# A change to a kernel

A Trainium2 kernel in raw Bass. Each change is traced through the code before it is run; then its result is given, and at the end why.

## The inputs

The reference program's inputs, by name, type and shape:

~~~text
x: float32 [8, 512, 1024]
ctx_2048: float32 [8, 512, 1024]
g_xattn: float32 [1]
g_ffn: float32 [1]
L0_xattn_time_decay: float32 [1024]
L0_xattn_time_first: float32 [1024]
L0_ffn_conv_w: float32 [1024, 2]
L0_ffn_Wq: float32 [1024, 512]
L0_ffn_Wk: float32 [1024, 512]
L0_ffn_Wv: float32 [1024, 1024]
L0_ffn_Wg: float32 [1024, 1024]
L0_ffn_router_w: float32 [16, 64, 2]
L0_ffn_Wout: float32 [1024, 1024]
~~~

## The kernel

This version passes the check below. Parts that the changes do not touch are left out, as marked.

~~~python
from contextlib import ExitStack
import concourse.bass as bass
from concourse import mybir
F32 = mybir.dt.float32
F16 = mybir.dt.float16
BF16 = mybir.dt.bfloat16
ALU = mybir.AluOpType
ACT = mybir.ActivationFunctionType
AX_X = mybir.AxisListType.X
AMAX = bass.bass_isa.ReduceOp.max
P = 128
NB = 8
TT = P // NB
SEG = TT + 1
C = 1024
KC = C // P
SQ = 32
CB = C // SQ
BB = SQ // TT
HALF = C // 2
H = 16
DK = 32
DV = 64
HG = 4
NG = H // HG
EPS = 1e-5
SHIFT = 40.0
U_MAX = 87.0
TINY = 1e-30
LN_BOUND = float(C) ** 0.5
HEAD_BOUND = float(DV) ** 0.5
W_TOP = 2.0 ** 14
H_TOP = 2.0 ** 15
G_TOP = 2.0 ** 14
UNITS = ("q", "k", "v0", "v1", "g0", "g1", "o0", "o1")
UQ, UK, UV, UG, UO = 0, 1, 2, 4, 6
def flamingo_layer(nc, x, ctxt, g_xattn, g_ffn, decay_cols, first_cols, conv_cols, w_q, w_k, w_v, w_g,
                   router, w_out, identity, causal, cos_rows, sin_rows, count_rows, head_rows, out):
    T = x.shape[1]
    N = T // TT
    LOOPED = (N - 3) // 3 * 3
    w_src = [w_q, w_k, w_v[:, 0:HALF], w_v[:, HALF:C], w_g[:, 0:HALF], w_g[:, HALF:C],
             w_out[:, 0:HALF], w_out[:, HALF:C]]
    with ExitStack() as ctx:
        def sb(name, shape, dt=F32):
            return ctx.enter_context(nc.sbuf_tensor(name, shape, dt))
        def bank(name):
            return ctx.enter_context(nc.psum_tensor(name, [P, HALF], F32))
        def sem(name):
            return ctx.enter_context(nc.semaphore(name))
        w_hi = sb("w_hi", [P, len(UNITS), KC, HALF], F16)
        w_lo = sb("w_lo", [P, len(UNITS), KC, HALF], F16)
        x_ring = sb("x_ring", [P, 3, C])
# ... lines 54 to 56 left out
        seg = sb("seg", [P, CB * BB * SEG])
        fa = sb("fa", [P, C])
        fb = sb("fb", [P, C])
        h_hi = sb("h_hi", [P, C], F16)
        h_lo = sb("h_lo", [P, C], F16)
# ... lines 62 to 84 left out
        def col(n):
            at[0] += n
            return small[:, at[0] - n:at[0]]
        dk = col(CB)
        eu = col(CB)
        cw0, cw1 = col(KC), col(KC)
        mx = col(len(UNITS) + 1)
        sw = col(len(UNITS) + 1)
        inv = col(len(UNITS))
# ... lines 94 to 108 left out
        ctmp = col(H)
        osum = col(H)
        ossq = col(H)
        ftmp = col(H)
        fac = col(H)
        gmx = col(1)
        grc = col(1)
        gsc = col(1)
        usc = col(2)
        carry_b = sb("carry_b", [P, CB * BB])
        carry_a = sb("carry_a", [P, CB * BB])
        ps_t = (bank("ps_t0"), bank("ps_t1"))
        ps_g = (bank("ps_g0"), bank("ps_g1"))
        ps_s = (bank("ps_s0"), bank("ps_s1"))
        ps_o = (bank("ps_o0"), bank("ps_o1"))
        s_const, s_w = sem("const_loaded"), [sem(f"weight_loaded{n}") for n in range(4)]
        s_x, s_vl, s_store = sem("x_loaded"), sem("v_loaded"), sem("out_stored")
        s_max, s_wsum, s_wall, s_wsc, s_whi, s_wlo = (sem(n) for n in
            ("max_done", "wsum_done", "wbound_all", "wscale_done", "whi_done", "wlo_done"))
        s_router, s_base = sem("router_loaded"), sem("base_done")
        s_ca, s_cv, s_cp = sem("const_act"), sem("const_dve"), sem("const_pool")
        s_xnp = sem("xn_transposed")
        s_ekt, s_evt, s_yt = sem("ek_transposed"), sem("ev_transposed"), sem("y_transposed")
        s_qp, s_kp, s_vp, s_gp, s_up = sem("q_proj"), sem("k_proj"), sem("v_proj"), sem("g_proj"), sem("out_proj")
        s_qtp, s_ktp, s_gtp = sem("q_transposed"), sem("k_transposed"), sem("gated_transposed")
        s_cump, s_sp, s_op = sem("cum_matmul"), sem("scores_matmul"), sem("o_matmul")
        s_bn1, s_ag1, s_rs1, s_nb1, s_e, s_ev = (sem(n) for n in
            ("bn1", "aggr1", "rstd1", "nbias1", "ek_done", "ev_done"))
        s_fda, s_fdb = sem("first_den"), sem("first_num")
        s_sca, s_scb, s_sva, s_svb = sem("scan_den"), sem("scan_num"), sem("save_den"), sem("save_num")
        s_den, s_num, s_rec, s_y, s_x2 = (sem(n) for n in
            ("den_done", "num_done", "recip_done", "y_done", "x2_done"))
        s_bn2, s_ag2, s_rs2, s_nb2, s_xn = (sem(n) for n in
            ("bn2", "aggr2", "rstd2", "nbias2", "xn_done"))
        s_z, s_z2, s_pre, s_h, s_hhi, s_hlo = (sem(n) for n in
# ... lines 144 to 161 left out
        flat = "p u k n -> p (u k n)"
        stage = (w_hi[:, UO:UO + 2, :, :].rearrange(flat).bitcast(F32),
                 w_lo[:, UO:UO + 2, :, :].rearrange(flat).bitcast(F32), work[:, 0, :], work[:, 1, :])
        def wait_lo(eng, u):
            eng.wait_ge(s_wlo, u + 1)
        def unit(w, u):
            return w[:, u, :, :].rearrange("p k n -> p (k n)")
        seg_rows = seg[:, :].rearrange("p (s t) -> p s t", t=SEG)
        def cbt(ap):
            return ap.rearrange("p (c b t) -> p c b t", c=CB, b=BB)
        def per_chunk(cols, lo, hi, n):
            return cols[:, lo:hi].rearrange("p (c o) -> p c o", o=1).to_broadcast([P, hi - lo, n])
        def per_head(cols, lo, hi, n):
            return cols[:, lo:hi].rearrange("p (h o) -> p h o", o=1).to_broadcast([P, hi - lo, n])
        def by_head(ap, d):
            return ap.rearrange("p (h d) -> p h d", d=d)
        def after(eng, s, value):
            if not isinstance(value, int) or value > 0:
                eng.wait_ge(s, value)
        def pipeline(eng, step):
            step(0, 0, True, True, True, False)
            with eng.Fori(1, LOOPED + 1, 3) as i:
                for r in range(3):
                    step(i + r, (1 + r) % 3, True, True, True, True)
            for i in range(LOOPED + 1, N - 2):
                step(i, i % 3, True, True, True, True)
            step(N - 2, (N - 2) % 3, True, True, False, True)
            step(N - 1, (N - 1) % 3, True, False, False, True)
            step(N, N % 3, False, False, False, True)
        def rotate(eng, E, i, half_of_tmp, src, dst, parts, done):
            scratch = tmp[:, half_of_tmp * HALF:(half_of_tmp + 1) * HALF]
# ... lines 193 to 202 left out
            eng.wait_ge(parts, 3 * (i + 1))
            E.tensor_tensor(dst, dst, scratch, ALU.add).then_inc(done, 1)
        @block.sync
        def _(sp):
            def load_x(j, slot):
                sp.dma_start(x_ring[:, slot, :], x[:, bass.ds(j * TT, TT), :]).then_inc(s_x, 16)
            def load_v(j):
                sp.dma_start(vx[:, :], ctxt[:, bass.ds(j * TT, TT), :]).then_inc(s_vl, 16)
            def load_unit(u):
                if u >= 4:
                    sp.wait_ge(s_whi, u - 3)
                    wait_lo(sp, u - 4)
                sp.dma_start(stage[u % 4].rearrange("p (k n) -> p k n", k=KC),
                             w_src[u].rearrange("(k p) n -> p k n", p=P)).then_inc(s_w[u % 4], 16)
            load_x(0, 0)
            load_v(0)
            for dst, src in ((dk, decay_cols), (eu, first_cols), (cw0, conv_cols[0]), (cw1, conv_cols[1]),
                             (ident[:, :], identity), (tg[:, 0:1], g_xattn.to_broadcast([P, 1])),
                             (tg[:, 1:2], g_ffn.to_broadcast([P, 1]))):
                sp.dma_start(dst, src).then_inc(s_const, 16)
            load_unit(0)
            load_unit(1)
            sp.wait_ge(s_x, 16)
            load_x(1, 1)
            load_unit(2)
            load_unit(3)
            for dst, src in ((causal_m[:, :], causal), (cos2[:, :], cos_rows), (sin2[:, :], sin_rows),
                             (cnt_c[:, :], count_rows), (head_m[:, :], head_rows),
                             (router_d[:, :], router[0:1, :].to_broadcast([P, C])),
                             (x_ring[:, 2, :], router[1:2, :].to_broadcast([P, C]))):
                sp.dma_start(dst, src).then_inc(s_router, 16)
            load_unit(4)
            load_unit(5)
            sp.wait_ge(s_xnp, 2)
            load_v(1)
            load_unit(6)
            load_unit(7)
            sp.wait_ge(s_base, 1)
            def step(i, slot, main, nxt, nxt2, prev):
                if prev:
                    after(sp, s_fin, 2 * i)
                    sp.dma_start(out[:, bass.ds((i - 1) * TT, TT), :], x_ring[:, (slot + 2) % 3, :])\
                      .then_inc(s_store, 16)
                if nxt2:
                    after(sp, s_store, 16 * i)
                    load_x(i + 2, (slot + 2) % 3)
                    after(sp, s_xnp, 2 * (i + 2))
                    load_v(i + 2)
            pipeline(sp, step)
            sp.wait_ge(s_store, 16 * N)
        @block.tensor
        def _(pe):
            def transposes(dst, src, s):
                for n in range(4):
                    last = nc.tensor.transpose(dst[:, n * P:(n + 1) * P], src[:, n * P:(n + 1) * P], ident[:, :])
                last.then_inc(s, 1)
            def project(dst, a_hi, a_lo, u, s, part=None):
                for kc in range(KC) if part is None else range(part * KC // 2, (part + 1) * KC // 2):
                    hi, lo = (a[:, kc * P:(kc + 1) * P] for a in (a_hi, a_lo))
                    nc.tensor.matmul(dst[:, :], hi, w_hi[:, u, kc, :], start=(kc == 0), stop=False)
                    nc.tensor.matmul(dst[:, :], hi, w_lo[:, u, kc, :], start=False, stop=False)
                    last = nc.tensor.matmul(dst[:, :], lo, w_hi[:, u, kc, :], start=False, stop=(kc == KC - 1))
                if part != 0:
                    last.then_inc(s, 1)
            def unit_ready(i, u):
                if isinstance(i, int) and i == 0:
                    pe.wait_ge(s_whi, u + 1)
                    wait_lo(pe, u)
            def step(i, slot, main, nxt, nxt2, prev):
                n, p = i + 1, i - 1
                if main:
# ... lines 274 to 314 left out
                if main and prev:
                    sign_sums(i)
                if nxt and not main:
                    xn_transposes(n, p, main, prev)
                if main:
                    for g in range(2):
# ... lines 321 to 325 left out
                        for part in range(2):
# ... lines 327 to 333 left out
                            elif (g, part) != (1, 1):
                                if (g, part) == (0, 1) and not prev:
                                    scores(i, 0)
                                    scores(i, 1)
                                if (g, part) == (0, 1) and nxt:
                                    xn_transposes(n, p, main, prev)
                                values(i, g)
# ... lines 341 to 343 left out
            def sign_sums(i):
                after(pe, s_sgn, i + 1)
                after(pe, s_p, 4 * i)
                nc.tensor.matmul(ps_s[0][:, 0:H], causal_m[:, :], sgn, start=True, stop=True).then_inc(s_cump, 1)
            def xn_transposes(n, p, main, prev):
                for g in range(2):
                    after(pe, s_xn, 2 * n + g + 1)
                    if main:
                        after(pe, (s_qt, s_kt)[g], n)
                    transposes(ps_t[g], vx[:, g * HALF:(g + 1) * HALF], s_xnp)
            def scores(i, g):
                after(pe, s_qb, 4 * i + g + 1)
                after(pe, s_kt, i + 1)
                after(pe, s_p, 4 * i + g - 1)
                if g == 0:
                    after(pe, s_cum, i + 1)
                nc.tensor.matmul(ps_s[g % 2][:, :], k_sb[:, g * P:(g + 1) * P], q_blk[g % 2],
                                 start=True, stop=True).then_inc(s_sp, 1)
            def values(i, g):
                after(pe, s_p, 4 * i + g + 1)
                after(pe, s_sv, i + 1)
                after(pe, s_o, 4 * i + g - 1)
                if g < 2:
                    after(pe, s_gtlo, 2 * i)
                for h in range(HG):
                    last = nc.tensor.matmul(ps_o[g % 2][:, h * P:(h + 1) * P], probs[g % 2][:, h * P:(h + 1) * P],
                                            v2[:, g * HG + h, :, :].rearrange("p s d -> p (s d)"),
                                            start=True, stop=True)
                last.then_inc(s_op, 1)
            pe.wait_ge(s_const, 16 * 7)
            step(-1, 2, False, True, True, False)
            pipeline(pe, step)
        @block.scalar
        def _(act):
            A = nc.scalar.activation
            act.wait_ge(s_const, 16 * 7)
            A(dk, dk, ACT.Exp).then_inc(s_ca, 1)
            act.wait_ge(s_ca, 1)
            A(dk, dk, ACT.Exp, scale=-1.0).then_inc(s_ca, 1)
            act.wait_ge(s_cv, 9)
            A(eu, eu, ACT.Exp).then_inc(s_ca, 1)
            A(tg, tg, ACT.Tanh).then_inc(s_ca, 1)
            A(delta[:, 0:KC], cw0, ACT.Abs).then_inc(s_ca, 1)
            A(sgn[:, 0:KC], cw1, ACT.Abs).then_inc(s_ca, 1)
            def bound_unit(u):
                act.wait_ge(s_w[u % 4], 16 * (u // 4 + 1))
                if u >= UO:
                    wait_lo(act, UG)
                A(unit(w_hi, u).bitcast(BF16), stage[u % 4], ACT.Abs, accum_out=mx[:, u:u + 1]).then_inc(s_wsum, 1)
            def split_unit(u):
                act.wait_ge(s_wsc, u + 1)
                A(unit(w_hi, u), stage[u % 4], ACT.Copy, scale=sw[:, u:u + 1]).then_inc(s_whi, 1)
            def exp_k(j, slot):
                act.wait_ge(s_nb1, j + 1)
                after(act, s_ekt, 2 * j)
                after(act, s_ev, j)
                for g in range(2):
                    part = slice(g * HALF, (g + 1) * HALF)
                    A(ek[:, part], x_ring[:, slot, part], ACT.Exp, scale=rs1, bias=nb1).then_inc(s_e, 1)
            def step(i, slot, main, nxt, nxt2, prev):
                n, p = i + 1, i - 1
                if prev:
                    after(act, s_oc, p + 1)
                    after(act, s_sp, 4 * (p + 1))
                    A(squares, o_sb, ACT.Square).then_inc(s_sq, 1)
                if main:
                    if isinstance(i, int) and i == 0:
                        wait_lo(act, UO)
                        wait_lo(act, UO + 1)
                    act.wait_ge(s_qp, i + 1)
                    after(act, s_qb, 4 * i)
                    A(q_sb, ps_g[0][:, :], ACT.Silu, scale=inv[:, UQ:UQ + 1]).then_inc(s_q, 1)
                    act.wait_ge(s_kp, i + 1)
                    after(act, s_sp, 4 * i)
                    A(k_sb, ps_g[1][:, :], ACT.Copy, scale=inv[:, UK:UK + 1]).then_inc(s_k, 1)
                if main:
                    copy_v(i, 0)
                    act.wait_ge(s_qtp, i + 1)
                    A(q_sb, ps_t[0][:, :], ACT.Copy).then_inc(s_qt, 1)
                    act.wait_ge(s_ktp, i + 1)
                    A(k_sb, ps_t[1][:, :], ACT.Copy).then_inc(s_kt, 1)
                if prev:
                    for g in range(2):
                        act.wait_ge(s_gtp, 2 * p + g + 1)
                        act.wait_ge(s_ss, p + 1)
                        A(gt_hi[:, g * HALF:(g + 1) * HALF], ps_o[g][:, :], ACT.Copy).then_inc(s_gthi, 1)
                if main:
                    copy_v(i, 1)
                    act.wait_ge(s_dl, 2 * (i + 1))
                    after(act, s_cf, i)
                    A(pr, delta, ACT.Abs).then_inc(s_th, 1)
                    act.wait_ge(s_th, 2 * i + 1)
                    A(pr, pr, ACT.Tanh, scale=0.5).then_inc(s_th, 1)
                if main:
                    q_block(i, 0)
                    q_block(i, 1)
                if nxt:
                    normed_x(n, (slot + 1) % 3)
                if main:
                    q_block(i, 2)
                    q_block(i, 3)
                    silu_gate(i, 0)
                if nxt:
                    silu_h(n)
                    split_h(n, 0)
                if main:
                    silu_gate(i, 1)
                if nxt:
                    split_h(n, 1)
                if nxt2:
                    exp_k(i + 2, (slot + 2) % 3)
            def normed_x(n, slot):
                act.wait_ge(s_nb2, n + 1)
                act.wait_ge(s_evt, 2 * (n + 1))
                for g in range(2):
                    part = slice(g * HALF, (g + 1) * HALF)
                    A(vx[:, part], x_ring[:, slot, part], ACT.Identity, scale=rs2, bias=nb2).then_inc(s_xn, 1)
            def silu_h(n):
                act.wait_ge(s_pre, n + 1)
                A(fa[:, :], fa[:, :], ACT.Silu).then_inc(s_h, 1)
            def split_h(n, g):
                act.wait_ge(s_h, n + 1)
                after(act, s_gp, 2 * n)
                A(h_hi[:, g * HALF:(g + 1) * HALF], fa[:, g * HALF:(g + 1) * HALF], ACT.Copy,
                  scale=sw[:, len(UNITS):len(UNITS) + 1]).then_inc(s_hhi, 1)
            def q_block(i, g):
                after(act, s_sp, 4 * i + g - 1)
                if g < 2:
                    after(act, s_up, 2 * i)
                act.wait_ge(s_qt, i + 1)
                for h in range(HG):
                    last = A(q_blk[g % 2][:, h * P:(h + 1) * P], q_sb[:, g * P:(g + 1) * P], ACT.Copy,
                             scale=head_m[:, h:h + 1])
                last.then_inc(s_qb, 1)
            def silu_gate(i, g):
                act.wait_ge(s_gp, 2 * i + g + 1)
                after(act, s_og, i)
                after(act, s_gm, i)
                A(sg[:, g * HALF:(g + 1) * HALF], ps_g[g][:, :], ACT.Silu,
                  scale=inv[:, UG + g:UG + g + 1]).then_inc(s_sg, 1)
            def copy_v(i, g):
                act.wait_ge(s_vp, 2 * i + g + 1)
                after(act, s_op, 4 * i)
                A(v2[:, g * 8:(g + 1) * 8, 0, :], by_head(ps_g[g][:, :], DV), ACT.Copy,
                  scale=inv[:, UV + g:UV + g + 1]).then_inc(s_vc, 1)
            exp_k(0, 0)
            bound_unit(0)
            bound_unit(1)
            split_unit(0)
            bound_unit(2)
            split_unit(1)
            bound_unit(3)
            split_unit(2)
            normed_x(0, 0)
            bound_unit(4)
            split_unit(3)
            silu_h(0)
            split_h(0, 0)
            split_h(0, 1)
            split_unit(4)
            bound_unit(5)
            split_unit(5)
            exp_k(1, 1)
            bound_unit(6)
            split_unit(6)
            split_unit(7)
            pipeline(act, step)
        @block.vector
        def _(dve):
            V = nc.vector
            U = len(UNITS)
            def scale_of(u, top, count):
                dve.wait_ge(s_wall, count)
                V.tensor_scalar(mx[:, u:u + 1], mx[:, u:u + 1], TINY, None, ALU.max).then_inc(s_sm, 1)
                dve.wait_ge(s_sm, 3 * count - 2)
                V.reciprocal(sw[:, u:u + 1], mx[:, u:u + 1]).then_inc(s_sm, 1)
                dve.wait_ge(s_sm, 3 * count - 1)
                V.tensor_scalar(sw[:, u:u + 1], sw[:, u:u + 1], top, None, ALU.mult).then_inc(s_sm, 1)
                dve.wait_ge(s_sm, 3 * count)
            def set_scale(u):
                scale_of(u, W_TOP, u + 2)
                V.tensor_scalar(inv[:, u:u + 1], mx[:, u:u + 1], mx[:, U:U + 1],
                                LN_BOUND / (W_TOP * H_TOP), ALU.mult, ALU.mult).then_inc(s_wsc, 1)
            def lo_unit(u):
                dve.wait_ge(s_whi, u + 1)
                if u >= UO:
                    wait_lo(dve, UG + 1)
                V.scalar_tensor_tensor(unit(w_lo, u), stage[u % 4], sw[:, u:u + 1], unit(w_hi, u),
                                       ALU.mult, ALU.subtract).then_inc(s_wlo, 1)
            def norm_stats(j, src, st, mv, s_bn, s_ag):
                after(dve, s_ag, j)
                for g in range(2):
                    last = V.bn_stats(st[:, 6 * g:6 * g + 6], src[:, g * HALF:(g + 1) * HALF])
                last.then_inc(s_bn, 1)
                dve.wait_ge(s_cv, 8)
                dve.wait_ge(s_bn, j + 1)
                V.bn_aggr(mv, st).then_inc(s_ag, 1)
            def recurrence_terms(n, src, carry, saved, turned, dst, first):
                after(dve, saved, n)
                V.tensor_copy(seg_rows[:, :, 0], carry[:, :]).then_inc(turned, 1)
                V.transpose(seg_rows[:, :, 1:SEG], src).then_inc(turned, 1)
                dve.wait_ge(turned, 2 * (n + 1))
                V.tensor_tensor(cbt(dst), seg_rows[:, :, 1:SEG].rearrange("p (c b) t -> p c b t", b=BB),
                                eu.rearrange("p (c o q) -> p c o q", o=1, q=1).to_broadcast([P, CB, BB, TT]),
                                ALU.mult).then_inc(first, 1)
            def scan(n, first, scanned, carry, saved):
                dve.wait_ge(first, n + 1)
                V.tensor_tensor_scan(seg[:, :], decay[:, :], seg[:, :], 0.0, ALU.mult, ALU.add).then_inc(scanned, 1)
                dve.wait_ge(scanned, n + 1)
                V.tensor_copy(carry[:, :], seg_rows[:, :, TT]).then_inc(saved, 1)
                if isinstance(n, int) and n == 0:
                    V.tensor_copy(seg_rows[:, :, 0], seg_rows[:, :, 1]).then_inc(s_y0, 1)
                    dve.wait_ge(s_y0, 1 if carry is carry_b else 2)
            def add_state(dst, done):
                rows = dst.rearrange("p (s t) -> p s t", t=TT)
                V.tensor_tensor(rows, rows, seg_rows[:, :, 0:TT], ALU.add).then_inc(done, 1)
            def step(i, slot, main, nxt, nxt2, prev):
                n, p = i + 1, i - 1
                o_h = by_head(o_sb, DV)
                if prev:
                    dve.wait_ge(s_o, 4 * (p + 1))
                    after(dve, s_oc, p)
                    V.tensor_reduce(osum, o_h, AX_X, ALU.add).then_inc(s_os, 1)
                    dve.wait_ge(s_os, p + 1)
                    V.tensor_scalar(osum, osum, 1.0 / DV, None, ALU.mult).then_inc(s_os2, 1)
                    dve.wait_ge(s_os2, p + 1)
                    V.tensor_tensor(o_h, o_h, per_head(osum, 0, H, DV), ALU.subtract).then_inc(s_oc, 1)
                if nxt:
                    denominator_terms(n)
                if prev:
                    dve.wait_ge(s_sq, p + 1)
                    V.tensor_reduce(ossq, by_head(squares, DV), AX_X, ALU.add).then_inc(s_ss, 1)
                if nxt:
                    denominator_scan(n)
                if prev:
# ... lines 579 to 584 left out
                if prev:
                    dve.wait_ge(s_f, p + 1)
                    dve.wait_ge(s_og, p + 1)
                    V.tensor_tensor(o_h, o_h, per_head(fac, 0, H, DV), ALU.mult).then_inc(s_gt, 1)
                if nxt:
                    numerator(n)
                if prev:
                    for g in range(2):
                        dve.wait_ge(s_gthi, 2 * p + g + 1)
                        part = slice(g * HALF, (g + 1) * HALF)
                        V.tensor_tensor(gt_lo[:, part], ps_o[g][:, :], gt_hi[:, part], ALU.subtract)\
                         .then_inc(s_gtlo, 1)
                if nxt:
                    recurrence_output(n, 0)
                if nxt:
                    recurrence_output(n, 1)
                if main:
                    for g in range(2):
                        dve.wait_ge(s_vr, 2 * i + g + 1)
                        V.tensor_reduce(delta[:, g * 8:(g + 1) * 8], by_head(tmp[:, g * HALF:(g + 1) * HALF], DV),
                                        AX_X, ALU.add).then_inc(s_dl, 1)
                    dve.wait_ge(s_dl, 2 * (i + 1))
                    after(dve, s_sv, i)
                    V.tensor_scalar(sgn, delta, 0.0, 2.0, ALU.is_ge, ALU.mult).then_inc(s_ob, 1)
                    dve.wait_ge(s_ob, 5 * i + 1)
                    V.tensor_scalar(sgn, sgn, -1.0, None, ALU.add).then_inc(s_sgn, 1)
                if prev:
                    dve.wait_ge(s_us, p + 1)
                    final(p, 0, (slot + 2) % 3)
                if nxt:
                    residual(n, (slot + 1) % 3)
                if main:
                    dve.wait_ge(s_cump, i + 1)
                    after(dve, s_cf, i)
                    V.tensor_tensor(ctmp, ps_s[0][:, 0:H], sgn, ALU.mult).then_inc(s_cum, 1)
                    dve.wait_ge(s_cum, i + 1)
                    V.tensor_scalar(ctmp, ctmp, cnt_c[:, :], None, ALU.add).then_inc(s_pr, 1)
                    dve.wait_ge(s_pr, 3 * i + 1)
                    V.reciprocal(ctmp, ctmp).then_inc(s_pr, 1)
                    dve.wait_ge(s_th, 2 * (i + 1))
                    V.tensor_scalar(pr, pr, 0.5 * DK ** -0.5, 0.5 * DK ** -0.5, ALU.mult, ALU.add).then_inc(s_pr, 1)
                    dve.wait_ge(s_pr, 3 * (i + 1))
                    V.tensor_tensor(coef, pr, ctmp, ALU.mult).then_inc(s_cf, 1)
                if prev:
                    final(p, 1, (slot + 2) % 3)
                if main:
                    mask(i, 0)
                    mask(i, 1)
                if nxt:
                    conv_products(n, 0)
                    conv_products(n, 1)
                if nxt:
                    conv_sum(n)
                if main:
# ... lines 639 to 642 left out
                if nxt2:
                    first_norm(i + 2, (slot + 2) % 3)
                if nxt:
                    h_low(n)
                if main:
                    head_out(i, 2)
                    head_out(i, 3)
            def final(p, g, slot):
                part = slice(g * HALF, (g + 1) * HALF)
                dve.wait_ge(s_up, 2 * p + g + 1)
                V.scalar_tensor_tensor(x_ring[:, slot, part], ps_g[g][:, :], usc[:, g:g + 1], x_ring[:, slot, part],
                                       ALU.mult, ALU.add).then_inc(s_fin, 1)
            def denominator_terms(n):
                dve.wait_ge(s_e, 2 * (n + 1))
                after(dve, s_hlo, 2 * n)
                after(dve, s_pre, n)
                recurrence_terms(n, ek[:, :], carry_b, s_sva, s_ekt, fa[:, :], s_fda)
            def denominator_scan(n):
                scan(n, s_fda, s_sca, carry_b, s_sva)
                add_state(fa[:, :], s_den)
            def numerator(n):
                dve.wait_ge(s_ev, n + 1)
                after(dve, s_yt, n)
                dve.wait_ge(s_den, n + 1)
                recurrence_terms(n, vx[:, :], carry_a, s_svb, s_evt, fb[:, :], s_fdb)
                scan(n, s_fdb, s_scb, carry_a, s_svb)
                add_state(fb[:, :], s_num)
            def recurrence_output(n, g):
                part = slice(g * HALF, (g + 1) * HALF)
                dve.wait_ge(s_den, n + 1)
                V.reciprocal(fa[:, part], fa[:, part]).then_inc(s_rec, 1)
                dve.wait_ge(s_num, n + 1)
                dve.wait_ge(s_rec, 2 * n + g + 1)
                V.tensor_tensor(fb[:, part], fb[:, part], fa[:, part], ALU.mult).then_inc(s_y, 1)
            def residual(n, slot):
                xs = x_ring[:, slot, :]
                dve.wait_ge(s_y, 2 * (n + 1))
                V.transpose(fa[:, :], fb[:, :]).then_inc(s_yt, 1)
                dve.wait_ge(s_yt, n + 1)
                V.scalar_tensor_tensor(xs, fa[:, :], tg[:, 0:1], xs, ALU.mult, ALU.add).then_inc(s_x2, 1)
                dve.wait_ge(s_x2, n + 1)
                norm_stats(n, xs, st2, mv2, s_bn2, s_ag2)
            def conv_sum(n):
                dve.wait_ge(s_z, 2 * (n + 1))
                dve.wait_ge(s_z2, 2 * (n + 1))
                now = fa[:, :].rearrange("p (c n) -> p c n", n=P)[:, :, TT:P]
                past = seg[:, 0:C].rearrange("p (c n) -> p c n", n=P)[:, :, 0:P - TT]
                V.tensor_tensor(now, now, past, ALU.add).then_inc(s_pre, 1)
            def h_low(n):
                for g in range(2):
                    dve.wait_ge(s_hhi, 2 * n + g + 1)
                    part = slice(g * HALF, (g + 1) * HALF)
                    V.scalar_tensor_tensor(h_lo[:, part], fa[:, part], sw[:, U:U + 1], h_hi[:, part],
                                           ALU.mult, ALU.subtract).then_inc(s_hlo, 1)
            def conv_products(n, g):
                dve.wait_ge(s_x2, n + 1)
                dve.wait_ge(s_num, n + 1)
                dve.wait_ge(s_xnp, 2 * n + g + 1)
                V.tensor_tensor(fa[:, g * HALF:(g + 1) * HALF].rearrange("p (c n) -> p c n", n=P),
                                ps_t[g][:, :].rearrange("p (c n) -> p c n", n=P),
                                per_chunk(cw1, 4 * g, 4 * g + 4, P), ALU.mult).then_inc(s_z, 1)
                V.tensor_tensor(seg[:, g * HALF:(g + 1) * HALF].rearrange("p (c n) -> p c n", n=P),
                                ps_t[g][:, :].rearrange("p (c n) -> p c n", n=P),
                                per_chunk(cw0, 4 * g, 4 * g + 4, P), ALU.mult).then_inc(s_z2, 1)
            def mask(i, g):
                dve.wait_ge(s_sp, 4 * i + g + 1)
                after(dve, s_op, 4 * i + g - 1)
                if g < 2:
                    dve.wait_ge(s_ktp, i + 1)
                V.tensor_tensor(probs[g % 2].rearrange("p (h l) -> p h l", h=HG),
                                ps_s[g % 2][:, :].rearrange("p (h l) -> p h l", h=HG),
                                causal_m[:, :].rearrange("p (o l) -> p o l", o=1)
                                .to_broadcast([P, HG, P]), ALU.mult).then_inc(s_p, 1)
            def gate_scale(i):
                dve.wait_ge(s_sg, 2 * (i + 1))
                after(dve, s_us, i)
                V.tensor_reduce(gmx, sg, AX_X, ALU.max, apply_absolute_value=True).then_inc(s_gm, 1)
                dve.wait_ge(s_gm, i + 1)
                V.tensor_scalar(gmx, gmx, TINY, None, ALU.max).then_inc(s_gm2, 1)
                dve.wait_ge(s_gm2, i + 1)
                after(dve, s_gs, i)
# ... lines 724 to 727 left out
                V.tensor_scalar(gsc, grc, G_TOP / HEAD_BOUND, None, ALU.mult).then_inc(s_gs, 1)
            def first_norm(j, slot):
                dve.wait_ge(s_x, 16 * (j + 1))
                norm_stats(j, x_ring[:, slot, :], st1, mv1, s_bn1, s_ag1)
            def head_out(i, g):
                dve.wait_ge(s_op, 4 * i + g + 1)
                after(dve, s_gtp, 2 * i)
                both = ps_o[g % 2][:, :].rearrange("p (h s d) -> p h s d", h=HG, s=2)
                part = by_head(tmp[:, g * HG * DV:(g + 1) * HG * DV], DV)
                V.tensor_tensor(part, both[:, :, 1, :], per_head(sgn, g * HG, (g + 1) * HG, DV), ALU.mult)\
                 .then_inc(s_ob, 1)
                dve.wait_ge(s_ob, 5 * i + g + 2)
                V.tensor_tensor(by_head(o_sb[:, g * HG * DV:(g + 1) * HG * DV], DV), both[:, :, 0, :], part,
                                ALU.add).then_inc(s_o, 1)
            for cols, value in ((nhalf, -0.5), (eps_c, EPS), (dv_c, 1.0 / DV), (shift1, -SHIFT), (shift2, 0.0)):
                V.memset(cols, value).then_inc(s_cv, 1)
            V.memset(carry_a[:, :], 0.0).then_inc(s_cv, 1)
            V.memset(carry_b[:, :], 0.0).then_inc(s_cv, 1)
            V.memset(decay[:, :], 0.0).then_inc(s_cv, 1)
            dve.wait_ge(s_const, 16 * 7)
            V.tensor_scalar(eu, eu, U_MAX, None, ALU.min).then_inc(s_cv, 1)
            first_norm(0, 0)
            dve.wait_ge(s_cv, 9)
            dve.wait_ge(s_ca, 6)
            V.tensor_copy(cbt(decay[:, :])[:, :, :, 1:SEG],
                          dk.rearrange("p (c o q) -> p c o q", o=1, q=1).to_broadcast([P, CB, BB, TT]))\
             .then_inc(s_cv, 1)
            V.tensor_tensor(delta[:, 0:KC], delta[:, 0:KC], sgn[:, 0:KC], ALU.add).then_inc(s_cv, 1)
            dve.wait_ge(s_cv, 11)
            V.tensor_reduce(mx[:, U:U + 1], delta[:, 0:KC], AX_X, ALU.max).then_inc(s_max, 1)
            scale_of(U, H_TOP / LN_BOUND, 1)
            denominator_terms(0)
            denominator_scan(0)
            numerator(0)
            set_scale(0)
            recurrence_output(0, 0)
            recurrence_output(0, 1)
            set_scale(1)
            lo_unit(0)
            residual(0, 0)
            set_scale(2)
            lo_unit(1)
            set_scale(3)
            conv_products(0, 0)
            conv_products(0, 1)
            conv_sum(0)
            first_norm(1, 1)
            set_scale(4)
            lo_unit(2)
            h_low(0)
            lo_unit(3)
            set_scale(5)
            lo_unit(4)
            dve.wait_ge(s_router, 16 * 7)
            V.tensor_tensor(router_d[:, :], router_d[:, :], x_ring[:, 2, :], ALU.subtract).then_inc(s_base, 1)
            dve.wait_ge(s_w[(U - 1) % 4], 32)
            V.tensor_reduce(mx[:, U - 1:U], stage[(U - 1) % 4], AX_X, ALU.max,
                            apply_absolute_value=True).then_inc(s_max, 1)
            set_scale(6)
            set_scale(7)
            lo_unit(5)
            lo_unit(6)
            for g in range(2):
                V.tensor_scalar(base[:, g:g + 1], mx[:, UO + g:UO + g + 1], tg[:, 1:2], 1.0 / W_TOP,
                                ALU.mult, ALU.mult).then_inc(s_base, 1)
            lo_unit(7)
            dve.wait_ge(s_base, 3)
            pipeline(dve, step)
        @block.gpsimd
        def _(pool):
            G = nc.gpsimd
            U = len(UNITS)
            def bound_all(u, s, count):
                pool.wait_ge(s, count)
                G.partition_all_reduce(mx[:, u:u + 1], mx[:, u:u + 1], P, AMAX).then_inc(s_wall, 1)
            def norm_scale(j, mv, ve, rs, nm, nb, shift, s_ag, s_rs, s_nb):
                pool.wait_ge(s_ag, j + 1)
                G.tensor_tensor(ve, mv[:, 1:2], eps_c[:, 0:1], ALU.add).then_inc(s_rs, 1)
                pool.wait_ge(s_rs, 3 * j + 1)
                G.tensor_tensor(rs, ve, nhalf[:, 0:1], ALU.pow).then_inc(s_rs, 1)
                pool.wait_ge(s_rs, 3 * j + 2)
                after(pool, s_nb, j)
                G.tensor_tensor(nm, mv[:, 0:1], rs, ALU.mult).then_inc(s_rs, 1)
                pool.wait_ge(s_rs, 3 * j + 3)
                G.tensor_tensor(nb, shift, nm, ALU.subtract).then_inc(s_nb, 1)
            def first_scale(j):
                norm_scale(j, mv1, ve1, rs1, nm1, nb1, shift1, s_ag1, s_rs1, s_nb1)
            def second_scale(j):
                norm_scale(j, mv2, ve2, rs2, nm2, nb2, shift2, s_ag2, s_rs2, s_nb2)
            def exp_kv(j):
                pool.wait_ge(s_e, 2 * (j + 1))
                pool.wait_ge(s_vl, 16 * (j + 1))
                G.tensor_tensor(vx[:, :], vx[:, :], ek[:, :], ALU.mult).then_inc(s_ev, 1)
            def head_factors(p):
                pool.wait_ge(s_ss, p + 1)
                pool.wait_ge(s_cf, p + 1)
                G.tensor_tensor(ftmp, coef, coef, ALU.mult).then_inc(s_fp, 1)
                pool.wait_ge(s_fp, 6 * p + 1)
                G.tensor_tensor(ftmp, ftmp, ossq, ALU.mult).then_inc(s_fp, 1)
                pool.wait_ge(s_fp, 6 * p + 2)
                G.tensor_tensor(ftmp, ftmp, dv_c, ALU.mult).then_inc(s_fp, 1)
                pool.wait_ge(s_fp, 6 * p + 3)
                G.tensor_tensor(ftmp, ftmp, eps_c, ALU.add).then_inc(s_fp, 1)
                pool.wait_ge(s_fp, 6 * p + 4)
                G.tensor_tensor(fac, ftmp, nhalf, ALU.pow).then_inc(s_fp, 1)
                pool.wait_ge(s_fp, 6 * p + 5)
                G.tensor_tensor(fac, fac, coef, ALU.mult).then_inc(s_fp, 1)
                pool.wait_ge(s_fp, 6 * p + 6)
                pool.wait_ge(s_gs, p + 1)
                G.tensor_tensor(fac, fac, gsc.to_broadcast([P, H]), ALU.mult).then_inc(s_f, 1)
            def step(i, slot, main, nxt, nxt2, prev):
                n, p = i + 1, i - 1
                if prev:
                    head_factors(p)
                    pool.wait_ge(s_sq, p + 1)
                    pool.wait_ge(s_sg, 2 * (p + 1))
                    G.tensor_tensor(o_sb, o_sb, sg, ALU.mult).then_inc(s_og, 1)
                if main:
                    pool.wait_ge(s_k, i + 1)
                    after(pool, s_op, 4 * i)
                    after(pool, s_o, 4 * i)
                    rotate(pool, G, i, 1, k_sb, rot_k, s_r1k, s_rk)
                    pool.wait_ge(s_rk, i + 1)
                    pool.wait_ge(s_rq, i + 1)
                    for g in range(2):
                        pool.wait_ge(s_vc, 2 * i + g + 1)
                        G.tensor_tensor(by_head(tmp[:, g * HALF:(g + 1) * HALF], DV), v2[:, g * 8:(g + 1) * 8, 0, :],
                                        by_head(router_d[:, g * HALF:(g + 1) * HALF], DV), ALU.mult)\
                         .then_inc(s_vr, 1)
                if nxt:
                    second_scale(n)
                if main:
                    pool.wait_ge(s_sgn, i + 1)
                    G.tensor_tensor(v2[:, :, 1, :], v2[:, :, 0, :], per_head(sgn, 0, H, DV), ALU.mult)\
                     .then_inc(s_sv, 1)
                if nxt2:
                    first_scale(i + 2)
                if nxt2:
                    exp_kv(i + 2)
            pool.wait_ge(s_cv, 8)
            first_scale(0)
            bound_all(U, s_max, 1)
            exp_kv(0)
            for u in range(4):
                bound_all(u, s_wsum, u + 1)
            second_scale(0)
            bound_all(4, s_wsum, 5)
            first_scale(1)
            bound_all(5, s_wsum, 6)
            exp_kv(1)
            bound_all(6, s_wsum, 7)
            bound_all(U - 1, s_max, 2)
            pool.wait_ge(s_router, 16 * 7)
            pool.wait_ge(s_base, 1)
            pipeline(pool, step)
_INPUTS = ("x", "ctx_2048", "g_xattn", "g_ffn", "decay", "first", "conv", "wq", "wk", "wv", "wg", "router", "wout",
           "identity", "causal", "cos", "sin", "count", "heads")
def _shape_constants():
    import numpy as np
    f = np.float32
    t, b = np.arange(P) % TT, np.arange(P) // TT
    inv_freq = (f(1.0) / f(10000.0) ** (np.arange(0, DK, 2, dtype=f) / f(DK))).astype(f)
    angle = b.astype(f)[:, None] * inv_freq[None, :]
    cos, sin = np.cos(angle).astype(f), np.sin(angle).astype(f)
    return {
        "identity": np.eye(P, dtype=f),
        "causal": ((t[:, None] == t[None, :]) & (b[:, None] <= b[None, :])).astype(f),
# ... lines 895 to 899 left out
def kernel(**inputs):
# ... lines 901 to 904 left out
    layout = {
        "x": a["x"], "ctx_2048": a["ctx_2048"],
        "g_xattn": a["g_xattn"].reshape(1, 1), "g_ffn": a["g_ffn"].reshape(1, 1),
        "decay": np.tile(a["L0_xattn_time_decay"].reshape(CB, SQ).T, (P // SQ, 1)),
        "first": np.tile(a["L0_xattn_time_first"].reshape(CB, SQ).T, (P // SQ, 1)),
# ... lines 910 to 916 left out
    for name in _INPUTS:
        arr = np.ascontiguousarray(layout[name])
        arrays[f"in_{name}"] = arr
        args.append(nc.dram_tensor(f"in_{name}", arr.shape, mybir.dt.from_np(arr.dtype), kind="ExternalInput").ap())
    out = nc.dram_tensor("out", a["x"].shape, F32, kind="ExternalOutput").ap()
    flamingo_layer(nc, *args, out)
    r = run_bass_kernel_spmd(nc, [arrays], core_ids=[0])
    return r.results[0]["out"]
~~~

## The check

Each version is built for the chip and then run in the instruction-level simulator with its race detector on. The run must end, and the outputs must be finite and agree with the reference within bounds. A version can fail by a data race, a semaphore race, a deadlock, NaN or inf, wrong values, a read of memory that it has not written, or a refusal by the build. The simulator fills memory that was never written with NaN and refuses most reads of bytes that still belong to an earlier tile.

## Change 1, to the kernel above

~~~diff
--- before.py
+++ after.py
@@ -125,7 +125,7 @@
         s_x, s_vl, s_store = sem("x_loaded"), sem("v_loaded"), sem("out_stored")
         s_max, s_wsum, s_wall, s_wsc, s_whi, s_wlo = (sem(n) for n in
             ("max_done", "wsum_done", "wbound_all", "wscale_done", "whi_done", "wlo_done"))
-        s_router, s_base = sem("router_loaded"), sem("base_done")
+        s_router, s_base, s_wpart = sem("router_loaded"), sem("base_done"), sem("wsum_part")
         s_ca, s_cv, s_cp = sem("const_act"), sem("const_dve"), sem("const_pool")
         s_xnp = sem("xn_transposed")
         s_ekt, s_evt, s_yt = sem("ek_transposed"), sem("ev_transposed"), sem("y_transposed")
@@ -222,22 +222,23 @@
                 sp.dma_start(dst, src).then_inc(s_const, 16)
             load_unit(0)
             load_unit(1)
+            load_unit(2)
+            load_unit(3)
+            load_unit(4)
             sp.wait_ge(s_x, 16)
             load_x(1, 1)
-            load_unit(2)
-            load_unit(3)
+            load_unit(5)
             for dst, src in ((causal_m[:, :], causal), (cos2[:, :], cos_rows), (sin2[:, :], sin_rows),
                              (cnt_c[:, :], count_rows), (head_m[:, :], head_rows),
                              (router_d[:, :], router[0:1, :].to_broadcast([P, C])),
                              (x_ring[:, 2, :], router[1:2, :].to_broadcast([P, C]))):
                 sp.dma_start(dst, src).then_inc(s_router, 16)
-            load_unit(4)
-            load_unit(5)
             sp.wait_ge(s_xnp, 2)
             load_v(1)
             load_unit(6)
             load_unit(7)
-            sp.wait_ge(s_base, 1)
+            sp.wait_ge(s_wpart, 4)
+            sp.wait_ge(s_x, 32)
             def step(i, slot, main, nxt, nxt2, prev):
                 if prev:
                     after(sp, s_fin, 2 * i)
@@ -387,11 +388,20 @@
             A(sgn[:, 0:KC], cw1, ACT.Abs).then_inc(s_ca, 1)
             def bound_unit(u):
                 act.wait_ge(s_w[u % 4], 16 * (u // 4 + 1))
+                if u < UO:
+                    A(unit(w_hi, u).bitcast(BF16), stage[u % 4], ACT.Abs, accum_out=mx[:, u:u + 1])\
+                     .then_inc(s_wsum, 1)
+                    return
+                act.wait_ge(s_base, 1)
+                free = x_ring[:, 2, :].bitcast(BF16)
+                for g in range(2):
+                    after(act, s_wpart, 2 * (u - UO) + g)
+                    A(free, stage[u % 4][:, g * 2 * C:(g + 1) * 2 * C], ACT.Abs,
+                      accum_out=osum[:, 2 * (u - UO) + g:2 * (u - UO) + g + 1]).then_inc(s_wpart, 1)
+            def split_unit(u):
+                act.wait_ge(s_wsc, u + 1)
                 if u >= UO:
                     wait_lo(act, UG)
-                A(unit(w_hi, u).bitcast(BF16), stage[u % 4], ACT.Abs, accum_out=mx[:, u:u + 1]).then_inc(s_wsum, 1)
-            def split_unit(u):
-                act.wait_ge(s_wsc, u + 1)
                 A(unit(w_hi, u), stage[u % 4], ACT.Copy, scale=sw[:, u:u + 1]).then_inc(s_whi, 1)
             def exp_k(j, slot):
                 act.wait_ge(s_nb1, j + 1)
@@ -488,25 +498,26 @@
                   scale=inv[:, UV + g:UV + g + 1]).then_inc(s_vc, 1)
             exp_k(0, 0)
             bound_unit(0)
+            split_unit(0)
             bound_unit(1)
-            split_unit(0)
             bound_unit(2)
             split_unit(1)
             bound_unit(3)
+            bound_unit(4)
             split_unit(2)
+            split_unit(3)
             normed_x(0, 0)
-            bound_unit(4)
-            split_unit(3)
+            split_unit(4)
+            bound_unit(5)
+            split_unit(5)
             silu_h(0)
             split_h(0, 0)
             split_h(0, 1)
-            split_unit(4)
-            bound_unit(5)
-            split_unit(5)
-            exp_k(1, 1)
             bound_unit(6)
+            bound_unit(7)
             split_unit(6)
             split_unit(7)
+            exp_k(1, 1)
             pipeline(act, step)
         @block.vector
         def _(dve):
@@ -612,11 +623,14 @@
                     dve.wait_ge(s_us, p + 1)
                     final(p, 0, (slot + 2) % 3)
                 if nxt:
-                    residual(n, (slot + 1) % 3)
+                    output_transpose(n)
                 if main:
                     dve.wait_ge(s_cump, i + 1)
                     after(dve, s_cf, i)
                     V.tensor_tensor(ctmp, ps_s[0][:, 0:H], sgn, ALU.mult).then_inc(s_cum, 1)
+                if nxt:
+                    residual(n, (slot + 1) % 3)
+                if main:
                     dve.wait_ge(s_cum, i + 1)
                     V.tensor_scalar(ctmp, ctmp, cnt_c[:, :], None, ALU.add).then_inc(s_pr, 1)
                     dve.wait_ge(s_pr, 3 * i + 1)
@@ -674,10 +688,11 @@
                 dve.wait_ge(s_num, n + 1)
                 dve.wait_ge(s_rec, 2 * n + g + 1)
                 V.tensor_tensor(fb[:, part], fb[:, part], fa[:, part], ALU.mult).then_inc(s_y, 1)
+            def output_transpose(n):
+                dve.wait_ge(s_y, 2 * (n + 1))
+                V.transpose(fa[:, :], fb[:, :]).then_inc(s_yt, 1)
             def residual(n, slot):
                 xs = x_ring[:, slot, :]
-                dve.wait_ge(s_y, 2 * (n + 1))
-                V.transpose(fa[:, :], fb[:, :]).then_inc(s_yt, 1)
                 dve.wait_ge(s_yt, n + 1)
                 V.scalar_tensor_tensor(xs, fa[:, :], tg[:, 0:1], xs, ALU.mult, ALU.add).then_inc(s_x2, 1)
                 dve.wait_ge(s_x2, n + 1)
@@ -758,34 +773,32 @@
             scale_of(U, H_TOP / LN_BOUND, 1)
             denominator_terms(0)
             denominator_scan(0)
+            set_scale(0)
             numerator(0)
-            set_scale(0)
+            lo_unit(0)
+            set_scale(1)
             recurrence_output(0, 0)
+            set_scale(2)
             recurrence_output(0, 1)
-            set_scale(1)
-            lo_unit(0)
-            residual(0, 0)
-            set_scale(2)
             lo_unit(1)
             set_scale(3)
+            output_transpose(0)
+            residual(0, 0)
+            set_scale(4)
+            lo_unit(2)
+            lo_unit(3)
+            set_scale(5)
             conv_products(0, 0)
             conv_products(0, 1)
             conv_sum(0)
-            first_norm(1, 1)
-            set_scale(4)
-            lo_unit(2)
-            h_low(0)
-            lo_unit(3)
-            set_scale(5)
-            lo_unit(4)
             dve.wait_ge(s_router, 16 * 7)
             V.tensor_tensor(router_d[:, :], router_d[:, :], x_ring[:, 2, :], ALU.subtract).then_inc(s_base, 1)
-            dve.wait_ge(s_w[(U - 1) % 4], 32)
-            V.tensor_reduce(mx[:, U - 1:U], stage[(U - 1) % 4], AX_X, ALU.max,
-                            apply_absolute_value=True).then_inc(s_max, 1)
+            first_norm(1, 1)
+            h_low(0)
+            lo_unit(4)
             set_scale(6)
+            lo_unit(5)
             set_scale(7)
-            lo_unit(5)
             lo_unit(6)
             for g in range(2):
                 V.tensor_scalar(base[:, g:g + 1], mx[:, UO + g:UO + g + 1], tg[:, 1:2], 1.0 / W_TOP,
@@ -838,10 +851,10 @@
             def step(i, slot, main, nxt, nxt2, prev):
                 n, p = i + 1, i - 1
                 if prev:
-                    head_factors(p)
                     pool.wait_ge(s_sq, p + 1)
                     pool.wait_ge(s_sg, 2 * (p + 1))
                     G.tensor_tensor(o_sb, o_sb, sg, ALU.mult).then_inc(s_og, 1)
+                    head_factors(p)
                 if main:
                     pool.wait_ge(s_k, i + 1)
                     after(pool, s_op, 4 * i)
@@ -868,15 +881,18 @@
             first_scale(0)
             bound_all(U, s_max, 1)
             exp_kv(0)
-            for u in range(4):
+            for u in range(5):
                 bound_all(u, s_wsum, u + 1)
             second_scale(0)
-            bound_all(4, s_wsum, 5)
+            bound_all(5, s_wsum, 6)
             first_scale(1)
-            bound_all(5, s_wsum, 6)
+            for u in range(UO, U):
+                n = u - UO
+                pool.wait_ge(s_wpart, 2 * (n + 1))
+                G.tensor_tensor(mx[:, u:u + 1], osum[:, 2 * n:2 * n + 1], osum[:, 2 * n + 1:2 * n + 2], ALU.add)\
+                 .then_inc(s_wsum, 1)
+                bound_all(u, s_wsum, u + 1)
             exp_kv(1)
-            bound_all(6, s_wsum, 7)
-            bound_all(U - 1, s_max, 2)
             pool.wait_ge(s_router, 16 * 7)
             pool.wait_ge(s_base, 1)
             pipeline(pool, step)
~~~

### Trace

1. Hunks in order.
- New semaphore s_wpart.
- Sync: units 2, 3 and 4 load before load_x(1,1), unit 5 before the router loads. The final s_base wait becomes s_wpart 4 and s_x 32.
- ACT: bound_unit for 6 and 7 writes scratch over x_ring slot 2 and accumulates into osum columns 0..3. The wait_lo(UG) wait moves into split_unit. The prologue is reordered.
- DVE step: the output transpose splits from residual, and the ctmp product comes between them.
- DVE prologue: reordered, and the direct max of unit 7 is removed.
- Pool: the o_sb*sg product precedes head_factors. Pool adds osum pairs into mx and increments s_wsum. exp_kv(1) comes last.

2. Early prologue, does it deadlock? Sync's load_unit(4) waits s_whi 1 and s_wlo 1. ACT runs exp_k(0), bound 0, split 0. Split 0 needs s_wsc 1 from set_scale(0), which needs s_wall 2. Pool gives that after bound_all(U), exp_kv(0) (s_e 2, s_vl 16) and bound_all(0). DVE then runs numerator(0) and lo_unit(0), so unit 4 loads. load_unit(5) needs s_whi 2 and s_wlo 2. set_scale(1) and set_scale(2) need bounds 1 and 2, whose loads 1 and 2 are already issued, then split 1 and lo_unit(1) follow. No cycle.

3. Middle prologue. set_scale(3) needs bound 3. output_transpose(0) and residual(0,0) have s_y 2. set_scale(4) needs s_wall 6, that is bound_all(4), now ahead of second_scale(0) on Pool, and ACT bound 4 needs only load 4. lo_unit(2) and lo_unit(3) need splits 2 and 3, which need s_wsc 3 and 4, already given. set_scale(5) needs s_wall 7: Pool passes second_scale(0) on s_ag2 1. ACT runs normed_x(0) on s_nb2 1, split 4 on s_wsc 5, and bound 5 on load 5. This goes through.

4. Late prologue. conv_products(0) needs s_xnp 2, from PE after normed_x. The router subtraction needs s_router 112, whose DMAs follow load_unit(5), already issued. first_norm(1,1) needs s_x 32. h_low(0) needs s_hhi 2: ACT split 5 has s_wsc 6, and silu_h(0) has s_pre 1. Load 6 needs s_xnp 2, s_whi 3, s_wlo 3; load 7 needs 4 and 4. Both are met. Bounds 6 and 7 wait s_base 1, given before h_low. Pool has first_scale(1) on s_ag1 2, then s_wpart 2 and bound_all(6), giving s_wall 8 for set_scale(6). Split 6 needs s_wsc 7 and s_wlo 5, and DVE has done lo_unit(4). set_scale(7) needs s_wall 9, from s_wpart 4, and ACT issues bound 7 before split 6. exp_k(1,1) has s_nb1 2, s_ekt 2, s_ev 1. Pool's exp_kv(1) then has s_e 4 and s_vl 32. Every wait can be met.

5. Are the counters still aligned? DVE scale order is U,0,...,7, so count 1..9 matches `3 * count`. s_wlo increments in order 0..7, and s_whi likewise. Two engines now increment s_wsum: ACT for 1..6, Pool for 7 and 8. Pool's bound_all(5) waited 6 before its first own increment, so 7 cannot be met by another mix. The printed lines contain no wait by another engine.

6. Does the scratch have the right size and life? x_ring[:,2,:] is 1024 fp32, viewed as 2048 bf16. `stage[...][:, g*2*C:(g+1)*2*C]` is 2048 elements, and the two halves cover the 4096 of a unit. The router row in slot 2 is read by the subtraction that raises s_base to 1, which ACT waits for. Successive scratch writes wait s_wpart 1, 2 and 3. Sync issues load_x(2,2) only after s_wpart 4. That closes both sides.

7. What did the removed Sync wait on s_base protect? The subtraction once came after first_norm(1,1), so s_base implied s_x 32. It now comes before, and the added `sp.wait_ge(s_x, 32)` keeps load_x(2) out of the count until load_x(1) has fully landed. This matters because engine completions of two DMAs can mix in one semaphore, as the Trainium skill's DMA page says.

8. osum: ACT writes separate columns with accum_out, and Pool waits s_wpart 2 or 4 before adding. DVE's first other write to osum is in step 1, after s_wall 9, which follows the Pool reads. Pool operands are SBUF [P,1], legal. Pool's add into mx is followed by bound_all's own wait on s_wsum, which satisfies the GPSIMD page's demand for a wait between Pool instructions.

9. Removed wait_lo(UG) in the bound: w_hi units 6 and 7 are stage 0, holding unit 4. The bound no longer writes there. Split 6 and 7 do, and wait s_wlo 5. Stage 1 lies in w_lo 6 and 7; lo_unit(6) waits s_wlo 6. Stages 2 and 3 are overwritten by loads 6 and 7 after their lo units.

10. Values: unit 7 gets a sum of magnitudes instead of a maximum. With 4096 weights the scale falls by a few thousand at most, so scaled weights are of order 1 to 10. The fp16 high part keeps its relative precision, and the low part keeps about 2^-24 absolute, as for units 0 to 6, which already use sums. base and inv use the same mx. Bounds still hold.

11. rs1, nb1, mv1 reuse: first_scale(1) overwrites rs1 after exp_kv(0) has waited s_e 2, so exp_k(0) has read it. bn_aggr for j=1 overwrites mv1 after s_wall waits that follow first_scale(0). In step 0, first_norm(2) comes after s_wall 9, and first_scale(2) after exp_kv(1).

12. DVE step: s_cump is now awaited before residual(n). Could PE need residual(n) before sign_sums(i)? With prev, sign_sums(i) stands before the xn_transposes call, the visible consumer of s_xn; it needs s_sgn i+1, issued earlier by DVE. Without prev, scores(i,0) precedes xn_transposes and waits s_cum, so the sums must come earlier still. Lines 274 to 314 and 321 to 333 are left out. ACT's path to s_th waits s_dl 2(i+1) and s_cf i, both issued by DVE ahead of residual(n).

13. Pool step: o_sb*sg waits s_sq and s_sg. head_factors still reads coef, ossq and gsc, and DVE waits s_f p+1 before any later rewrite of coef. DVE also waits s_og before multiplying o_sb. For p=0 the s_cf 1 needed comes from DVE's previous step. The last step, i=N, has the same pair of waits. Whether the left-out DVE lines 579 to 584 lean on the old order is not visible.

14. Weighing: no cycle or unordered pair appears. The riskiest new access is ACT's scratch over x_ring slot 2, closed by `act.wait_ge(s_base, 1)` before and `sp.wait_ge(s_wpart, 4)` after. The forecast is that the version passes, with residual doubt on the left-out lines.

Verdict before the run: it passes the check (chance of passing: 86 in 100).

### Result

The version passed the check.

## Why change 1 passed

A near version failed with a semaphore race:

~~~text
SemaphoreRace: SP (I-89) increments semaphore 105:x_loaded from 32 to 48 and is not ordered after DVE (I-3507)'s wait for it >= 32, which can be met by SP (I-69) (incremented it to 32) and also by this update: on hardware the wait may pass after either.
~~~

From that version to this one:

~~~diff
--- before.py
+++ after.py
@@ -239,4 +239,5 @@
             load_unit(7)
             sp.wait_ge(s_wpart, 4)
+            sp.wait_ge(s_x, 32)
             def step(i, slot, main, nxt, nxt2, prev):
                 if prev:
~~~

The weakest place is the count on `s_x`. In the kernel before the change, DVE issued `first_norm(1, 1)`, which waits for `s_x` 32, before the router subtraction that raises `s_base` to 1. Sync waited for `s_base` 1 before its pipeline, so the wait for 32 had already passed when `load_x(2, 2)` was issued.

The change puts the subtraction ahead of `first_norm(1, 1)` and makes Sync wait on `sp.wait_ge(s_wpart, 4)`. ACT's scratch passes wait for `s_base` 1, their weight loads and their own earlier passes, not for `s_x`. So `s_wpart` 4 does not imply `s_x` 32.

The near version ran that way. Its message has SP I-69 raising the count to 32, I-89 raising it from 32 to 48, and DVE I-3507 waiting for 32. By their values these are `load_x(1, 1)`, `load_x(2, 2)` and the wait in `first_norm(1, 1)`. The added `sp.wait_ge(s_x, 32)` makes the full 32 arrive before the third load is issued, so only the first two loads can meet DVE's wait.

The message decides the race. The Trainium skill's page on DMA bandwidth and descriptors gives the hardware reason: two DMAs in flight on one semaphore can mix their engine increments, so a count can pass before the earlier data has landed. Stale data in slot 1 on a chip was not run.

The trace in hindsight. The forecast was right. Step 7 decided it: it found that `s_base` used to imply `s_x` 32, that the reorder broke this, and that the added Sync wait replaces it. The near version's message confirms that reading. The last step ranked the scratch over `x_ring` slot 2 as the riskiest access, and the wait on `s_wpart` 4 does close that. The pass settles, for the simulator, the doubts in steps 12 and 13, which rested on left-out PE lines and on DVE lines 579 to 584.

To carry over. When a prologue is reordered and a DMA issuer waits on a different semaphore, check that the new wait still implies every earlier threshold on the semaphore the next DMA increments. If it does not, the issuer can wait for the earlier full count itself or be ordered after the wait that needs that count, or the next DMA can be given a semaphore of its own.
